# A change to a kernel

A Trainium2 kernel in raw Bass. Each change is traced through the code before it is run; then its result is given, and at the end why.

## The inputs

From the reference program:

~~~python
kernel_name = 'mk_flamingo_gated_d1_seqx_r8_e0e1d5'
~~~

The reference program's inputs, by name, type and shape:

~~~text
x: float32 [32, 64, 512]
ctx_4096: float32 [32, 64, 512]
g_xattn: float32 [1]
g_ffn: float32 [1]
L0_xattn_Wq: float32 [512, 512]
L0_xattn_bq: float32 [512]
L0_xattn_Wk: float32 [512, 512]
L0_xattn_bk: float32 [512]
L0_ffn_W_gate: float32 [512, 8]
L0_ffn_b_gate: float32 [8]
L0_ffn_W_e: float32 [8, 512, 512]
L0_ffn_b_e: float32 [8, 512]
~~~

## The kernel

This version passes the check below. Parts that the changes do not touch are left out, as marked.

~~~python
import concourse.bass as bass
from concourse import mybir
from contextlib import ExitStack
fp32 = mybir.dt.float32
fp32r = mybir.dt.float32r
fp16 = mybir.dt.float16
bf16 = mybir.dt.bfloat16
i32 = mybir.dt.int32
u32 = mybir.dt.uint32
ALU = mybir.AluOpType
ACT = mybir.ActivationFunctionType
AX = mybir.AxisListType
ds = bass.ds
P = 128
B, S, D = 32, 64, 512
E, TOPK = 8, 2
KC = D // P
N = B * S
TJ = 2
GT = TJ * P
GROUPS = N // GT
TILES = N // P
XR = 4
BLOCKS = (TOPK * N - E) // P + E
BU = 4
TURNS = (BLOCKS - 1) // BU
AHEAD = GROUPS - 3
EARLY = (AHEAD * TOPK * GT - E * (P - 1)) // P // BU * BU
CPE = N // P
COLS = (E + 1) * CPE
XU = 2
SCALE = float(D) ** -0.5
EPS = 1e-5
assert GROUPS % 2 == 0 and BLOCKS > TURNS * BU and EARLY >= 3 * BU and BLOCKS - TOPK * N // P < CPE
assert GROUPS == E
def gated_xattn_moe(nc, x, ctx_, g_x, g_f, Wq, bq, Wk, bk, Wg, bg, We, be, out):
# ... lines 37 to 40 left out
    h_dram = nc.dram_tensor("h_dram", [N + P, D], fp32, kind="Internal").ap()
    ids_dram = nc.dram_tensor("ids_dram", [P * COLS, 1], i32, kind="Internal").ap()
# ... lines 43 to 45 left out
    with ctx:
        def sb_in(stack, name, shape, dt):
            return stack.enter_context(nc.sbuf_tensor(name, shape, dt))
        def sem(name):
            return ctx.enter_context(nc.semaphore(name))
        def sb(name, shape, dt):
            return sb_in(ctx, name, shape, dt)
# ... lines 53 to 58 left out
        earlier = sb("earlier", [P, P], bf16)
# ... lines 60 to 64 left out
        half_neg = sb("half_neg", [P, TJ], fp32)
        gates = sb("gates", [P, 2], fp32)
        tanh_g = sb("tanh_g", [P, 2], fp32)
        ffn_gain = sb("ffn_gain", [P, 1], fp32)
        chosen = sb("chosen", [P, TJ, TOPK, E], bf16)
        taken = sb("taken", [P, E], bf16)
        ids = sb("ids", [P, 2, COLS], i32)
        gather_at = sb("gather_at", [P, BU], i32)
        add_at = sb("add_at", [P, BU], i32)
        gate = sb("gate", [1, 1], fp32)
        expert_of = sb("expert_of", [1, BLOCKS], i32)
        column_of = sb("column_of", [1, BLOCKS], i32)
        slot_prod = sb("slot_prod", [P, TJ, TOPK, E], fp32)
        rank_of = sb("rank_of", [P, TJ, TOPK], fp32)
        place = sb("place", [P, TJ, TOPK], fp32)
        place_i = sb("place_i", [P, TJ, TOPK], i32)
        slot_i = sb("slot_i", [P, TJ, TOPK], i32)
        slot_f = sb("slot_f", [P, TJ, TOPK], fp32)
        id_at = sb("id_at", [P, TJ * TOPK], i32)
        token_at = sb("token_at", [P, TJ], i32)
        count_i = sb("count_i", [1, E], i32)
        nblk_i = sb("nblk_i", [1, E], i32)
        nblk = sb("nblk", [1, E], fp32)
# ... lines 88 to 96 left out
        n_past = sb("n_past", [1, BLOCKS], fp32)
# ... lines 98 to 156 left out
        tp = [ctx.enter_context(nc.psum_tensor(f"tp{i}", [P, D], fp32)) for i in range(3)]
        gb = [ctx.enter_context(nc.psum_tensor(f"gb{i}", [P, D], fp32)) for i in range(2)]
        sc = [ctx.enter_context(nc.psum_tensor(f"sc{i}", [P, D], fp32)) for i in range(2)]
        mb = ctx.enter_context(nc.psum_tensor("mb", [P, D], fp32))
# ... lines 161 to 187 left out
        pt_done = sem("pt_done"); pt_evac = sem("pt_evac"); pv_done = sem("pv_done"); x1_ready = sem("x1_ready")
        st2_step = sem("st2_step"); rstd2_done = sem("rstd2_done"); h_ready = sem("h_ready")
        hT_done = sem("hT_done"); hT_evac = sem("hT_evac"); logits_done = sem("logits_done"); mask_step = sem("mask_step")
        mask_ready = sem("mask_ready"); ranks_done = sem("ranks_done"); row_summed = sem("row_summed")
        ranks_read = sem("ranks_read"); slot_step = sem("slot_step"); id_known = sem("id_known"); token_copied = sem("token_copied"); ids_stored = sem("ids_stored"); ids_filled = sem("ids_filled"); empty_stored = sem("empty_stored"); ids_in = sem("ids_in"); terms_done = sem("terms_done"); logits_read = sem("logits_read")
        w_hi_done = sem("w_hi_done"); w_lo_done = sem("w_lo_done")
        count_done = sem("count_done"); route_step = sem("route_step"); lists_known = sem("lists_known")
        row_in = [sem(f"row_in{u}") for u in range(BU)]
        xT_done = sem("xT_done"); xT_hi_done = sem("xT_hi_done"); xT_lo_done = sem("xT_lo_done")
        y_done = sem("y_done"); y_biased = sem("y_biased"); y_ready = sem("y_ready"); added = [sem(f"added{u}") for u in range(BU)]; h_pad_stored = sem("h_pad_stored")
        gather_known = sem("gather_known"); add_known = sem("add_known")
        block = ctx.enter_context(nc.Block())
        @block.sync
        def _(sp):
            sp.dma_start(wq_sb[:, :, :], Wq.rearrange("(p k) x -> p k x", p=P)).then_inc(proj_in, 16)
            sp.dma_start(wk_sb[:, :, :], Wk.rearrange("(p k) x -> p k x", p=P)).then_inc(proj_in, 16)
            sp.dma_start(x_sb[:, 0], x_v[:, 0]).then_inc(x_first[0], 16)
            sp.dma_start(bqk[:, 0, :], bq.rearrange("(p k) -> p k", p=P)).then_inc(bias_in, 16)
            sp.dma_start(bqk[:, 1, :], bk.rearrange("(p k) -> p k", p=P)).then_inc(bias_in, 16)
            sp.dma_start(x_sb[:, 1], x_v[:, 1]).then_inc(x_first[1], 16)
            sp.dma_start(c_sb[:, 0], c_v[:, 0]).then_inc(c_first, 16)
            sp.dma_start(gates[:, 0:1], g_x[None, :].to_broadcast([P, 1])).then_inc(small_in, 16)
# ... lines 210 to 216 left out
            def store_x1(g):
                sp.wait_ge(x1_ready, TJ * g + TJ)
                sp.dma_start(out_v[:, ds(g, 1)], x_sb[:, ds(g % XR, 1)]).then_inc(x1_stored, 16)
            def store_h(g, first):
                sp.wait_ge(h_ready, TJ * g + TJ)
                if not first:
                    sp.wait_ge(h_stored, 16 * g)
                sp.dma_start(h_v[:, ds(g, 1)], h_sb[:, None]).then_inc(h_stored, 16)
            def load_x(g):
                sp.wait_ge(x1_stored, 16 * g + 16)
                sp.wait_ge(x_in, 16 * g + 16)
                sp.dma_start(x_sb[:, ds(g % XR, 1)], x_v[:, ds(g + XR, 1)]).then_inc(x_in, 16)
            def load_c(g, parity):
                sp.wait_ge(pv_done, TJ * g + TJ)
                sp.wait_ge(c_in, 16 * g + 16)
                sp.dma_start(c_sb[:, parity:parity + 1], c_v[:, ds(g + 2, 1)]).then_inc(c_in, 16)
            sp.dma_start(out[N:N + P, :], x.rearrange("b s d -> (b s) d")[0:P, :]).then_inc(pad_stored, 16)
            sp.dma_start(h_dram[N:N + P, :], x.rearrange("b s d -> (b s) d")[0:P, :]).then_inc(h_pad_stored, 16)
            sp.wait_ge(ids_filled, 1)
            sp.dma_start(ids_v, ids[:, 0]).then_inc(empty_stored, 16)
            def load_w(e):
                sp.wait_ge(w_in, 16 * e)
                sp.dma_start(we_raw[:, ds(KC * e, KC), :], we_v[:, ds(KC * e, KC), :]).then_inc(w_in, 16)
            def group(g, parity, first):
                load_w(g + 1)
                store_x1(g)
                load_c(g, parity)
                store_h(g, first)
                load_x(g)
# ... lines 246 to 250 left out
            sp.wait_ge(pad_stored, 16)
            sp.wait_ge(h_pad_stored, 16)
            def load_ids(part, groups):
                sp.wait_ge(ids_stored, 16 * TJ * TOPK * groups)
                sp.dma_start(ids[:, part], ids_v).then_inc(ids_in, 16)
            for g in range(GROUPS - XR, GROUPS):
                if g + 1 < E:
# ... lines 258 to 263 left out
                if g == AHEAD:
                    load_ids(0, AHEAD)
                if g == GROUPS - 2:
                    sp.wait_ge(scores_done, TILES)
                    sp.wait_ge(terms_done, GROUPS)
                    sp.wait_ge(pv_done, TJ * g + TJ)
                    sp.dma_start(be_sb[:, :, :], be[None, :, :].to_broadcast([P, E, D])).then_inc(be_in, 16)
            sp.wait_ge(ids_in, 16)
            load_ids(1, GROUPS)
            for u in range(BU):
                sp.wait_ge(added[u], 16 * ((BLOCKS - 1 - u) // BU + 1))
        @block.scalar
        def _(act):
            def piece_hi(e, k):
                if k == 0:
                    act.wait_ge(w_in, 16 * e + 16)
                nc.scalar.copy(we_hi[:, ds(KC * e + k, 1), :], we_raw[:, ds(KC * e + k, 1), :]).then_inc(w_hi_done, 1)
            act.wait_ge(small_in, 64)
            nc.scalar.activation(tanh_g[:, :], gates[:, :], ACT.Tanh).then_inc(tanh_done, 1)
            for c in range(KC):
                act.wait_ge(m_done, c + 1)
                nc.scalar.copy(m_hi[:, c], m_ps[c][:, :]).then_inc(m_hi_done, 1)
            def evac_a(g, j):
                act.wait_ge(aT_done, TJ * g + j + 1)
                nc.scalar.copy(aT_hi[:, :, j * P:(j + 1) * P], tpv[a_tp[j]]).then_inc(aT_hi_done, 1)
            def evac_g(g, c):
                act.wait_ge(g_done, KC * g + c + 1)
                nc.scalar.activation(gT[:, c], gb[c % 2][:, 0:GT], ACT.Identity,
                                     bias=w_vec[:, c:c + 1]).then_inc(g_evac, 1)
            for j in range(TJ):
                evac_a(0, j)
            act.wait_ge(vec_evac, 1)
            for c in range(KC):
                evac_g(0, c)
            act.wait_ge(const_done, 1)
            def group(g, first, last, ahead):
                for j in range(TJ):
                    act.wait_ge(cT_done, TJ * g + j + 1)
                    nc.scalar.copy(cT[:, j], tpv[c_tp[j]]).then_inc(cT_evac, 1)
                for j in range(TJ):
                    act.wait_ge(neg_done, TJ * g + j + 1)
                    for r0 in (0, S):
                        rr = slice(r0, r0 + S)
                        e = nc.scalar.activation(p_sb[rr, j, r0:r0 + S], s_sb[rr, j], ACT.Exp,
                                                 bias=neg_peak[rr, j:j + 1], scale=SCALE,
                                                 accum_out=exp_sum[rr, j:j + 1])
                    e.then_inc(exp_done, 1)
                if not last:
                    evac_g(g + 1, 0)
                    evac_g(g + 1, 1)
                piece_hi(g, 0)
                if not first:
                    evac_h(g - 1)
                if not last:
                    evac_g(g + 1, 2)
                piece_hi(g, 1)
                for j in range(TJ):
                    act.wait_ge(pt_done, TJ * g + j + 1)
                    nc.scalar.copy(p_sb[:, j], sc[j][:, P:2 * P]).then_inc(pt_evac, 1)
                piece_hi(g, 2)
                if not last:
                    evac_g(g + 1, 3)
                if ahead:
                    for j in range(TJ):
                        evac_a(g + 2, j)
                piece_hi(g, 3)
            def evac_h(g, banks=[tpv[t] for t in h_tp]):
                for j in range(TJ):
                    act.wait_ge(hT_done, TJ * g + j + 1)
                    nc.scalar.copy(hT[:, j], banks[j]).then_inc(hT_evac, 1)
            for j in range(TJ):
                evac_a(1, j)
            group(0, True, False, True)
            with act.Fori(1, GROUPS - 2) as g:
                group(g, False, False, True)
            group(GROUPS - 2, False, False, False)
            group(GROUPS - 1, False, True, False)
            def block_hi(b, u):
                act.wait_ge(xT_done, b + 1)
                nc.scalar.copy(xT_hi[:, u % XU], tbv[u % XU]).then_inc(xT_hi_done, 1)
            for u in range(BU):
                block_hi(u, u)
                if u == 2:
                    evac_h(GROUPS - 1, last_hv)
            with act.Fori(1, TURNS) as i:
                for u in range(BU):
                    block_hi(i * BU + u, u)
            for b in range(TURNS * BU, BLOCKS):
                block_hi(b, b % BU)
        @block.vector
        def _(dve):
            nc.vector.memset(half_neg[:, :], -0.5).then_inc(filled, 1)
            nc.vector.memset(ident[:, :], 1.0).then_inc(filled, 1)
            nc.vector.memset(ones_b[:, :], 1.0).then_inc(filled, 1)
            nc.vector.memset(earlier[:, :], 1.0).then_inc(filled, 1)
            nc.vector.memset(p_sb[:, :, :], 0.0).then_inc(const_done, 1)
            nc.vector.memset(ones8[:, :], 1.0)
            nc.vector.memset(early[:, :], 0.0)
            nc.vector.memset(taken[:, :], 0.0).then_inc(mask_step, 1)
            def stats1(q, g):
                for j in range(TJ):
                    nc.vector.bn_stats(st1[:, j], x_sb[:, ds(g % XR, 1), j]).then_inc(st1_step, 1)
                dve.drain()
                for j in range(TJ):
                    nc.vector.bn_aggr(mv1[:, j], st1[:, j]).then_inc(st1_step, 1)
                dve.wait_ge(st1_step, 5 * q + 4)
                nc.vector.tensor_scalar(ve1[:, :], mv1[:, :, 1], EPS, None, ALU.add).then_inc(st1_step, 1)
            def norm1(q, g, first):
                dve.wait_ge(rstd1_done, q + 1)
                for j in range(TJ):
                    if not first:
                        dve.wait_ge(aT_done, TJ * (q - 1) + j + 1)
                    nc.vector.tensor_scalar(a_sb[:, j], x_sb[:, ds(g % XR, 1), j], mv1[:, j, 0:1],
                                            rstd1[:, j:j + 1], ALU.subtract, ALU.mult).then_inc(a_ready, 1)
            def lo_a(g, j):
                dve.wait_ge(aT_hi_done, TJ * g + j + 1)
                t = slice(j * P, (j + 1) * P)
                nc.vector.tensor_tensor(aT_lo[:, :, t], tpv[a_tp[j]], aT_hi[:, :, t].bitcast(fp32),
                                        ALU.subtract).then_inc(aT_lo_done, 1)
            def row_terms(g, first):
                if first:
                    dve.wait_ge(a_ready, TJ)
                else:
                    dve.drain()
                for j in range(TJ):
                    nc.vector.scalar_tensor_tensor(a_sb[:, j], a_sb[:, j], 1.0, u_rows[:, :], ALU.mult, ALU.mult,
                                                   accum_out=row_sum[:, j:j + 1]).then_inc(row_summed, 1)
                dve.wait_ge(row_summed, TJ * g + TJ)
                nc.vector.tensor_scalar(row_term[:, :], row_sum[:, :], bb[:, 0:1], None, ALU.add).then_inc(terms_done, 1)
            SS = 5
            def read_ranks(g):
                dve.wait_ge(ranks_done, g + 1)
                nc.vector.tensor_tensor(slot_prod[:, :, :, :], chosen[:, :, :, :],
                                        rk_ps[:, :, None, :].to_broadcast([P, TJ, TOPK, E]),
                                        ALU.mult).then_inc(ranks_read, 1)
            def slots(g, first):
                b0 = SS * g
                dve.wait_ge(ranks_read, g + 1)
                nc.vector.tensor_reduce(rank_of[:, :, :], slot_prod[:, :, :, :], AX.X, ALU.add).then_inc(slot_step, 1)
                dve.wait_ge(slot_step, b0 + 1)
                nc.vector.scalar_tensor_tensor(place[:, :, :], best_f[:, :, :], float(CPE * P), rank_of[:, :, :],
                                               ALU.mult, ALU.add).then_inc(slot_step, 1)
                dve.wait_ge(slot_step, b0 + 2)
                nc.vector.tensor_copy(place_i[:, :, :], place[:, :, :]).then_inc(slot_step, 1)
                dve.wait_ge(slot_step, b0 + 3)
                nc.vector.tensor_scalar(slot_i[:, :, :], place_i[:, :, :], P - 1, None,
                                        ALU.bitwise_and).then_inc(slot_step, 1)
                nc.vector.tensor_scalar(place[:, :, :], place[:, :, :], 1.0 / P, None, ALU.mult)
                dve.wait_ge(slot_step, b0 + 4)
                nc.vector.tensor_copy(slot_f[:, :, :], slot_i[:, :, :]).then_inc(slot_step, 1)
                dve.wait_ge(slot_step, b0 + 5)
                if not first:
                    dve.wait_ge(ids_stored, 16 * TJ * TOPK * g)
                nc.vector.scalar_tensor_tensor(id_at[:, :].rearrange("p (j c) -> p j c", c=TOPK), slot_f[:, :, :],
                                               COLS - 1.0 / P, place[:, :, :], ALU.mult, ALU.add).then_inc(id_known, 1)
            dve.wait_ge(x_first[0], 16)
            stats1(0, 0)
# ... lines 421 to 442 left out
            def soft(g, j):
                dve.wait_ge(scores_done, TJ * g + j + 1)
                if j == 0:
                    dve.wait_ge(terms_done, g + 1)
                for r0 in (0, S):
                    rr = slice(r0, r0 + S)
                    nc.vector.tensor_scalar(s_sb[rr, j], sc[j][rr, r0:r0 + S], row_term[rr, j:j + 1], None,
                                            ALU.add, ALU.max, accum_out=peak[rr, j:j + 1]).then_inc(peak_done, 1)
                dve.wait_ge(peak_done, 2 * (TJ * g + j + 1))
                nc.vector.tensor_scalar(neg_peak[:, j:j + 1], peak[:, j:j + 1], -SCALE, None,
                                        ALU.mult).then_inc(neg_done, 1)
            MS = 8
            def masks(g):
                b0 = MS * g + 1
                dve.wait_ge(logits_done, g + 1)
                nc.vector.tensor_tensor(logit[:, :, :], l_ps, bg_sb[:, None, :].to_broadcast([P, TJ, E]),
                                        ALU.add).then_inc(logits_read, 1)
                dve.drain()
                for j in range(TJ):
                    nc.vector.max(best[:, j], logit[:, j]).then_inc(mask_step, 1)
                dve.drain()
                for j in range(TJ):
                    nc.vector.max_index(best_at[:, j], best[:, j], logit[:, j]).then_inc(mask_step, 1)
                dve.wait_ge(mask_step, b0 + 4)
                nc.vector.tensor_copy(best_f[:, :, :], best_at[:, :, 0:TOPK]).then_inc(mask_step, 1)
                dve.wait_ge(mask_step, b0 + 5)
                nc.vector.tensor_tensor(chosen[:, :, :, :], iota_e[:, None, None, :].to_broadcast([P, TJ, TOPK, E]),
                                        best_f[:, :, :, None].to_broadcast([P, TJ, TOPK, E]),
                                        ALU.is_equal).then_inc(mask_step, 1)
                dve.wait_ge(mask_step, b0 + 6)
                nc.vector.tensor_tensor(mask[:, :, :], chosen[:, :, 0], chosen[:, :, 1], ALU.add).then_inc(mask_ready, 1)
            def taken_more(g):
                b0 = MS * g + 1
                nc.vector.tensor_tensor(taken[:, :], taken[:, :], mask[:, 0], ALU.add).then_inc(mask_step, 1)
                dve.wait_ge(mask_step, b0 + 7)
                nc.vector.tensor_tensor(taken[:, :], taken[:, :], mask[:, 1], ALU.add).then_inc(mask_step, 1)
            def norm2(g, first):
                dve.wait_ge(rstd2_done, g + 1)
                if not first:
                    dve.wait_ge(hT_done, TJ * g)
                    dve.wait_ge(h_stored, 16 * g)
                for j in range(TJ):
                    nc.vector.tensor_scalar(h_sb[:, j], x_sb[:, ds(g % XR, 1), j], mv2[:, j, 0:1],
                                            rstd2[:, j:j + 1], ALU.subtract, ALU.mult).then_inc(h_ready, 1)
            def after(n):
                dve.wait_ge(route_step, n)
            def lists(part):
                r0, b0, b1, late = (0, 0, EARLY, 0) if part == 0 else (16, EARLY, BLOCKS, 1)
                nb = b1 - b0
                b_shape = [1, nb, E]
                dve.wait_ge(count_done, part + 1)
                nc.vector.tensor_scalar(count_i[:, :], cnt_ps, float((P - 1) * late), None,
                                        ALU.add).then_inc(route_step, 1)
                after(r0 + 1)
                nc.vector.tensor_scalar(nblk_i[:, :], count_i[:, :], P.bit_length() - 1, None,
# ... lines 498 to 505 left out
                nc.vector.tensor_tensor_scan(blk_end[:, :], ones8[0:1, :], nblk[:, :], 0.0, ALU.mult,
                                             ALU.add).then_inc(route_step, 1)
                nc.vector.tensor_scalar(stride[:, :], nblk[:, :], -1.0, float(CPE), ALU.mult,
                                        ALU.add).then_inc(route_step, 1)
                after(r1 + 2)
                if late:
                    nc.vector.tensor_tensor(stride2[:, :], stride[:, :], early[:, 1:E + 1],
                                            ALU.add).then_inc(route_step, 1)
                    after(r1 + 3)
                    nc.vector.tensor_tensor(stride[:, :], stride2[:, :], early[:, 0:E],
                                            ALU.subtract).then_inc(route_step, 1)
                r2 = r1 + 2 + 2 * late
                nc.vector.tensor_tensor(past[:, 0:nb, :], iota_b[:, 0:nb, None].to_broadcast(b_shape),
                                        blk_end[:, None, :].to_broadcast(b_shape), ALU.is_ge).then_inc(route_step, 1)
                after(r2 + 1)
                nc.vector.tensor_tensor(skip[:, 0:nb, :], past[:, 0:nb, :], stride[:, None, :].to_broadcast(b_shape),
                                        ALU.mult).then_inc(route_step, 1)
                nc.vector.tensor_reduce(n_past[:, 0:nb], past[:, 0:nb, :], AX.X, ALU.add).then_inc(route_step, 1)
                after(r2 + 3)
                nc.vector.tensor_scalar(expert_of[:, b0:b1], n_past[:, 0:nb], float(E - 1), None,
                                        ALU.min).then_inc(lists_known, 1)
                nc.vector.tensor_reduce(skipped[:, 0:nb], skip[:, 0:nb, :], AX.X, ALU.add).then_inc(route_step, 1)
                nc.vector.tensor_scalar(column0[:, 0:nb], iota_b[:, 0:nb], early[:, 0:1], float(COLS * part),
                                        ALU.add, ALU.add).then_inc(route_step, 1)
                after(r2 + 5)
                nc.vector.tensor_tensor(column_of[:, b0:b1], column0[:, 0:nb], skipped[:, 0:nb],
                                        ALU.add).then_inc(lists_known, 1)
                if not late:
                    nc.vector.tensor_tensor(blk_first[:, :], blk_end[:, :], nblk[:, :], ALU.subtract).then_inc(route_step, 1)
                    nc.vector.tensor_scalar(early_end[:, :], blk_end[:, :], float(EARLY), None,
                                            ALU.min).then_inc(route_step, 1)
                    after(r2 + 7)
                    nc.vector.tensor_scalar(early_first[:, :], blk_first[:, :], float(EARLY), None,
                                            ALU.min).then_inc(route_step, 1)
                    after(r2 + 8)
                    nc.vector.tensor_tensor(early[:, 0:E], early_end[:, :], early_first[:, :],
                                            ALU.subtract).then_inc(route_step, 3)
            def group(g, first, last, ahead, second=False, ranked=True):
                for j in range(TJ):
                    soft(g, j)
                if ranked:
                    slots(g - 2, isinstance(g, int) and g == 2)
                if not first:
                    norm2(g - 1, second)
                if ahead:
                    if first:
                        dve.wait_ge(x_first[2], 16)
                    else:
                        dve.wait_ge(x_in, 16 * g)
                    stats1(g + 2, g + 2)
                if not last:
                    row_terms(g + 1, False)
                dve.wait_ge(exp_done, TJ * g + TJ)
                nc.vector.reciprocal(exp_inv[:, :], exp_sum[:, :]).then_inc(inv_done, 1)
                if ahead:
                    norm1(g + 2, g + 2, False)
                dve.wait_ge(inv_done, g + 1)
                nc.vector.tensor_scalar(att_gain[:, :], exp_inv[:, :], tanh_g[:, 0:1], None,
                                        ALU.mult).then_inc(att_gain_done, 1)
                if not first:
                    masks(g - 1)
                if isinstance(g, int) and g == AHEAD + 1:
                    lists(0)
                if ahead:
                    for j in range(TJ):
                        lo_a(g + 2, j)
                if not first:
                    read_ranks(g - 1)
                    taken_more(g - 1)
                dve.wait_ge(att_gain_done, g + 1)
                for j in range(TJ):
                    dve.wait_ge(pv_done, TJ * g + j + 1)
                    nc.vector.scalar_tensor_tensor(x_sb[:, ds(g % XR, 1), j], sc[j][:, :], att_gain[:, j:j + 1],
                                                   x_sb[:, ds(g % XR, 1), j], ALU.mult, ALU.add).then_inc(x1_ready, 1)
                dve.drain()
                for j in range(TJ):
                    nc.vector.bn_stats(st2[:, j], x_sb[:, ds(g % XR, 1), j]).then_inc(st2_step, 1)
                dve.drain()
                for j in range(TJ):
                    nc.vector.bn_aggr(mv2[:, j], st2[:, j]).then_inc(st2_step, 1)
                dve.wait_ge(st2_step, 5 * g + 4)
                nc.vector.tensor_scalar(ve2[:, :], mv2[:, :, 1], EPS, None, ALU.add).then_inc(st2_step, 1)
            group(0, True, False, True, ranked=False)
            group(1, False, False, True, second=True, ranked=False)
# ... lines 590 to 594 left out
            dve.wait_ge(gain_done, 1)
            dve.wait_ge(lists_known, 2)
            dve.wait_ge(x1_stored, 16 * (GROUPS - 2))
            def block_lo(b, u):
                dve.wait_ge(xT_hi_done, b + 1)
                nc.vector.tensor_tensor(xT_lo[:, u % XU], tbv[u % XU], xT_hi[:, u % XU].bitcast(fp32),
                                        ALU.subtract).then_inc(xT_lo_done, 1)
            def block_y(b, u, first, done=None):
                e = dve.value_load(expert_of[0:1, ds(b, 1)], min_val=0, max_val=E - 1)
                dve.wait_ge(y_done, b + 1)
                nc.vector.tensor_tensor(y_raw[:, u], yb[u][:, :], be_sb[:, ds(e, 1), :], ALU.add).then_inc(y_biased, 1)
                if not first:
                    dve.wait_ge(added[u], done)
                dve.wait_ge(y_biased, b + 1)
                nc.vector.tensor_scalar(y_sb[:, u], y_raw[:, u], 0.0, ffn_gain[:, 0:1], ALU.max,
                                        ALU.mult).then_inc(y_ready, 1)
            block_lo(0, 0)
            for b in range(2 * BU):
# ... lines 613 to 636 left out
        def _(pool):
            def piece_lo(e, k):
                n = KC * e + k
                pool.wait_ge(w_hi_done, n + 1)
                nc.gpsimd.tensor_tensor(we_lo[:, ds(n, 1), :], we_raw[:, ds(n, 1), :],
                                        we_hi[:, ds(n, 1), :].bitcast(fp32), ALU.subtract).then_inc(w_lo_done, 1)
            def rstd(q, steps, var_eps, rstd_, done):
                pool.wait_ge(steps, 5 * q + 5)
                nc.gpsimd.tensor_tensor(rstd_[:, :], var_eps[:, :], half_neg[:, :], ALU.pow).then_inc(done, 1)
            nc.gpsimd.memset(gate[:, :], 0.0)
            pool.wait_ge(filled, 4)
# ... lines 648 to 654 left out
            nc.gpsimd.iota(iota_b[:, :], [[1, BLOCKS]], base=0, channel_multiplier=0,
                           allow_small_or_imprecise_dtypes=True).then_inc(const_done, 1)
            nc.gpsimd.iota(token[:, :], [[P, TILES]], base=0, channel_multiplier=1).then_inc(const_done, 1)
            nc.gpsimd.iota(ids[:, 0], [[0, COLS]], base=N, channel_multiplier=1).then_inc(ids_filled, 1)
            rstd(1, st1_step, ve1, rstd1, rstd1_done)
            def store_ids(g, first):
                pool.wait_ge(id_known, g + 1)
                if first:
                    pool.wait_ge(empty_stored, 16)
                    pool.wait_ge(const_done, 6)
                else:
                    pool.wait_ge(ids_stored, 16 * TJ * TOPK * g)
                nc.gpsimd.tensor_copy(token_at[:, :], token[:, ds(TJ * g, TJ)]).then_inc(token_copied, 1)
                pool.wait_ge(token_copied, g + 1)
                nc.gpsimd.tensor_tensor(gate[:, :], gate[:, :], gate[:, :], ALU.add)
                for n in range(TJ * TOPK):
                    pool.indirect_dma_start(out=ids_dram, out_offset=bass.IndirectOffsetOnAxis(ap=id_at[:, n:n + 1], axis=0),
                                            in_=token_at[:, n // TOPK:n // TOPK + 1], in_offset=None).then_inc(ids_stored, 16)
            def group(g, ahead, ranked, first=False):
                if ahead:
                    rstd(g + 2, st1_step, ve1, rstd1, rstd1_done)
                if ranked:
                    store_ids(g - 2, first)
                for k in range(KC - 1):
                    piece_lo(g, k)
                rstd(g, st2_step, ve2, rstd2, rstd2_done)
                piece_lo(g, KC - 1)
            group(0, True, False)
            group(1, True, False)
            group(2, True, True, first=True)
            with pool.Fori(3, GROUPS - 2) as g:
                group(g, True, True)
            group(GROUPS - 2, False, True)
            def gather(b, u):
                known = h_dram[0:AHEAD * GT, :] if isinstance(b, int) and b < EARLY else h_dram
                pool.indirect_dma_start(out=rows[:, u, :], out_offset=None, in_=known,
                                        in_offset=bass.IndirectOffsetOnAxis(ap=gather_at[:, u:u + 1], axis=0)
                                        ).then_inc(row_in[u], 16)
            def add(b, u):
                pool.indirect_dma_start(out=out, out_offset=bass.IndirectOffsetOnAxis(ap=add_at[:, u:u + 1], axis=0),
                                        in_=y_sb[:, u, :], in_offset=None, compute_op=ALU.add).then_inc(added[u], 16)
            def pick(b, u, at, known):
                c = pool.value_load(column_of[0:1, ds(b, 1)], min_val=0, max_val=2 * COLS - 1)
                nc.gpsimd.tensor_copy(at[:, u:u + 1], flat_ids[:, ds(c, 1)]).then_inc(known, 1)
            flat_ids = ids[:, :, :].rearrange("p t c -> p (t c)")
            def turn(b, u, before, more):
                v = (u + 1) % BU
                pick(b, u, add_at, add_known)
                if more:
                    pool.wait_ge(xT_done, b + 2)
                    pick(b + BU + 1, v, gather_at, gather_known)
                    pool.wait_ge(gather_known, b + BU + 2)
                pool.wait_ge(add_known, b + 1)
                pool.wait_ge(y_ready, b + 1)
                if before is not None:
                    pool.wait_ge(added[(u - 1) % BU], before)
                nc.gpsimd.tensor_tensor(gate[:, :], gate[:, :], gate[:, :], ALU.add)
                add(b, u)
                if more:
                    gather(b + BU + 1, v)
            pool.wait_ge(lists_known, 2)
            pool.wait_ge(ids_in, 16)
            pool.wait_ge(h_stored, 16 * AHEAD)
            for u in range(BU):
                pick(u, u, gather_at, gather_known)
            pool.wait_ge(gather_known, BU)
            pool.wait_ge(g_done, KC * GROUPS)
            for u in range(BU):
                gather(u, u)
            store_ids(GROUPS - 3, False)
            for k in range(KC - 1):
                piece_lo(GROUPS - 1, k)
            rstd(GROUPS - 1, st2_step, ve2, rstd2, rstd2_done)
            piece_lo(GROUPS - 1, KC - 1)
            pool.wait_ge(xT_done, 1)
            pick(BU, 0, gather_at, gather_known)
            pool.wait_ge(gather_known, BU + 1)
            gather(BU, 0)
            store_ids(GROUPS - 2, False)
            pool.wait_ge(x1_stored, 16 * GROUPS)
            pool.wait_ge(pad_stored, 16)
            for b in range(EARLY - BU - 1):
                turn(b, b % BU, 16 * ((b - 1) // BU + 1) if b else None, True)
                if b == 4:
                    store_ids(GROUPS - 1, False)
            pool.wait_ge(lists_known, 4)
            pool.wait_ge(ids_in, 32)
            pool.wait_ge(h_stored, 16 * GROUPS)
            pool.wait_ge(h_pad_stored, 16)
            for b in range(EARLY - BU - 1, 2 * BU):
                turn(b, b % BU, 16 * ((b - 1) // BU + 1), True)
            with pool.Fori(2, TURNS - 1) as i:
                for u in range(BU):
                    turn(i * BU + u, u, 16 * i + 16 * ((u - 1) // BU + 1), True)
            for b in range((TURNS - 1) * BU, BLOCKS):
                turn(b, b % BU, 16 * ((b - 1) // BU + 1), b + BU + 1 < BLOCKS)
            for u in range(BU):
                pool.wait_ge(added[u], 16 * ((BLOCKS - 1 - u) // BU + 1))
        @block.tensor
        def _(pe):
            def chunks4(dst, src, done):
                for k in range(KC):
                    t = nc.tensor.transpose(dst[:, k * P:(k + 1) * P], src(k), ident[:, :])
                t.then_inc(done, 1)
            def product3(dst, k3, k_hi, k_lo, rhs_hi, rhs_lo):
                for k in range(k3):
                    nc.tensor.matmul(dst, k_hi(k), rhs_hi(k), start=(k == 0), stop=False)
                    nc.tensor.matmul(dst, k_hi(k), rhs_lo(k), start=False, stop=False)
                    last = nc.tensor.matmul(dst, k_lo(k), rhs_hi(k), start=False, stop=(k == k3 - 1))
                return last
# ... lines 765 to 781 left out
            def transpose_a(g, j):
                pe.wait_ge(a_ready, TJ * g + j + 1)
                chunks4(tp[a_tp[j]], lambda k: a_sb[:, j, k * P:(k + 1) * P], aT_done)
            def product_g(g, c, first):
                if not first or c >= 2:
                    pe.wait_ge(g_evac, KC * g + c - 1)
                cc = slice(c * P, (c + 1) * P)
                product3(gb[c % 2][:, 0:GT], KC, lambda k: m_hi[:, k, cc], lambda k: m_lo[:, k, cc],
                         lambda k: aT_hi[:, k, :], lambda k: aT_lo[:, k, :]).then_inc(g_done, 1)
# ... lines 791 to 800 left out
            def transpose_h(g, banks=[tp[t] for t in h_tp]):
                for j in range(TJ):
                    pe.wait_ge(h_ready, TJ * g + j + 1)
                    chunks4(banks[j], lambda k: h_sb[:, j, k * P:(k + 1) * P], hT_done)
            def logits(g, first):
                pe.wait_ge(hT_evac, TJ * g + TJ)
                if not first:
                    pe.wait_ge(ranks_read, g)
                for j in range(TJ):
                    for k in range(KC):
                        m = nc.tensor.matmul(l_ps[:, j], hT[:, j, k, :], wg_sb[:, k, :], start=(k == 0), stop=(k == KC - 1))
                m.then_inc(logits_done, 1)
            def ranks(g):
                pe.wait_ge(mask_ready, g + 1)
                pe.wait_ge(logits_read, g + 1)
                nc.tensor.matmul(rk_ps[:, 0], earlier[:, :], mask[:, 0], start=True, stop=False)
                m = nc.tensor.matmul(rk_ps[:, 0], ones_b[:, :], taken[:, :], start=False, stop=True)
                nc.tensor.matmul(rk_ps[:, 1], earlier[:, :], mask[:, 1], start=True, stop=False)
                nc.tensor.matmul(rk_ps[:, 1], ones_b[:, :], mask[:, 0], start=False, stop=False)
                return nc.tensor.matmul(rk_ps[:, 1], ones_b[:, :], taken[:, :], start=False, stop=True)
            def counts(g, read):
                pe.wait_ge(logits_read, read)
                pe.wait_ge(ranks_read, read - 1)
                pe.wait_ge(mask_step, 8 * g + 9)
                nc.tensor.matmul(cnt_full_ps, ones_b[:, :], taken[:, :], start=True, stop=True).then_inc(count_done, 1)
            def group(g, parity, first, last, ahead, second=False):
                if first:
                    pe.wait_ge(c_first, 16)
                else:
                    pe.wait_ge(c_in, 16 * g)
                if not last:
                    pe.wait_ge(aT_lo_done, TJ * (g + 1) + 1)
                for j in range(TJ):
                    chunks4(tp[c_tp[j]], lambda k: c_sb[:, parity, j, k * P:(k + 1) * P], cT_done)
                pe.wait_ge(g_evac, KC * g + KC)
                for j in range(TJ):
                    pe.wait_ge(cT_evac, TJ * g + j + 1)
                    if not first:
                        pe.wait_ge(x1_ready, TJ * (g - 1) + j + 1)
                    for k in range(KC):
                        m = nc.tensor.matmul(sc[j][:, 0:P], gT[:, k, j * P:(j + 1) * P], cT[:, j, k, :],
                                             start=(k == 0), stop=(k == KC - 1))
                    m.then_inc(scores_done, 1)
                if not last:
                    pe.wait_ge(aT_lo_done, TJ * (g + 1) + TJ)
                    product_g(g + 1, 0, False)
                    product_g(g + 1, 1, False)
                if not first:
                    transpose_h(g - 1)
                if not last:
                    product_g(g + 1, 2, False)
                if not first:
                    logits(g - 1, second)
                for j in range(TJ):
                    pe.wait_ge(exp_done, TJ * g + j + 1)
                    nc.tensor.transpose(sc[j][:, P:2 * P], p_sb[:, j], ident[:, :]).then_inc(pt_done, 1)
                if not last:
                    product_g(g + 1, 3, False)
                if ahead:
                    for j in range(TJ):
                        transpose_a(g + 2, j)
                if isinstance(g, int) and g == AHEAD + 1:
                    counts(AHEAD - 1, g)
                    pe.wait_ge(route_step, 1)
                if not first:
                    ranks(g - 1).then_inc(ranks_done, 1)
                for j in range(TJ):
                    pe.wait_ge(pt_evac, TJ * g + j + 1)
                    nc.tensor.matmul(sc[j][:, :], p_sb[:, j], c_sb[:, parity, j, :], start=True, stop=True).then_inc(pv_done, 1)
# ... lines 870 to 877 left out
            def transpose_rows(b, u, arrived):
                pe.wait_ge(row_in[u], arrived)
                chunks4(tb[u % XU], lambda k: rows[:, u, k * P:(k + 1) * P], xT_done)
            def block_product(b, u, first):
                e = pe.value_load(expert_of[0:1, ds(b, 1)], min_val=0, max_val=E - 1)
                pe.wait_ge(xT_lo_done, b + 1)
                if not first:
                    pe.wait_ge(y_biased, b - BU + 1)
                product3(yb[u][:, :], KC, lambda k: xT_hi[:, u % XU, k, :], lambda k: xT_lo[:, u % XU, k, :],
                         lambda k: we_hi[:, ds(e * KC + k, 1), :], lambda k: we_lo[:, ds(e * KC + k, 1), :]).then_inc(y_done, 1)
            pe.wait_ge(lists_known, 2)
            pe.wait_ge(w_lo_done, E * KC)
            pe.wait_ge(x1_ready, TILES)
            transpose_rows(0, 0, 16)
            for b in range(2 * BU):
# ... lines 893 to 900 left out
                if b == 4:
                    pe.wait_ge(ranks_read, GROUPS)
                    counts(GROUPS - 1, GROUPS)
            pe.wait_ge(lists_known, 4)
            with pe.Fori(2, TURNS) as i:
                for u in range(BU):
# ... lines 907 to 912 left out
_INS = ["x", "ctx_4096", "g_xattn", "g_ffn", "L0_xattn_Wq", "L0_xattn_bq", "L0_xattn_Wk", "L0_xattn_bk",
        "L0_ffn_W_gate", "L0_ffn_b_gate", "L0_ffn_W_e", "L0_ffn_b_e"]
def kernel(**inputs):
# ... lines 916 to 921 left out
    for name in _INS:
        a = _np.ascontiguousarray(inputs[name])
        arrays[f"in_{name}"] = a
        args.append(nc.dram_tensor(f"in_{name}", a.shape, _mybir.dt.from_np(a.dtype), kind="ExternalInput").ap())
    out = nc.dram_tensor("out_rows", (N + P, D), _mybir.dt.float32, kind="ExternalOutput").ap()
# ... lines 927 to 930 left out
~~~

## The check

Each version is built for the chip and then run in the instruction-level simulator with its race detector on. The run must end, and the outputs must be finite and agree with the reference within bounds. A version can fail by a data race, a semaphore race, a deadlock, NaN or inf, wrong values, a read of memory that it has not written, or a refusal by the build. The simulator fills memory that was never written with NaN and refuses most reads of bytes that still belong to an earlier tile.

## Change 1, to the kernel above

~~~diff
--- before.py
+++ after.py
@@ -71,9 +71,10 @@
         ids = sb("ids", [P, 2, COLS], i32)
         gather_at = sb("gather_at", [P, BU], i32)
         add_at = sb("add_at", [P, BU], i32)
-        gate = sb("gate", [1, 1], fp32)
+        gate = sb("gate", [1, 2], fp32)
         expert_of = sb("expert_of", [1, BLOCKS], i32)
         column_of = sb("column_of", [1, BLOCKS], i32)
+        same = sb("same", [1, BU - 1, BLOCKS], i32)
         slot_prod = sb("slot_prod", [P, TJ, TOPK, E], fp32)
         rank_of = sb("rank_of", [P, TJ, TOPK], fp32)
         place = sb("place", [P, TJ, TOPK], fp32)
@@ -194,9 +195,12 @@
         count_done = sem("count_done"); route_step = sem("route_step"); lists_known = sem("lists_known")
         row_in = [sem(f"row_in{u}") for u in range(BU)]
         xT_done = sem("xT_done"); xT_hi_done = sem("xT_hi_done"); xT_lo_done = sem("xT_lo_done")
-        y_done = sem("y_done"); y_biased = sem("y_biased"); y_ready = sem("y_ready"); added = [sem(f"added{u}") for u in range(BU)]; h_pad_stored = sem("h_pad_stored")
+        y_done = sem("y_done"); y_biased = sem("y_biased"); y_ready = sem("y_ready"); first_known = sem("first_known"); rows_free = sem("rows_free"); gated = sem("gated"); added = [sem(f"added{u}") for u in range(BU)]; h_pad_stored = sem("h_pad_stored")
         gather_known = sem("gather_known"); add_known = sem("add_known")
         block = ctx.enter_context(nc.Block())
+        flat_ids = ids[:, :, :].rearrange("p t c -> p (t c)")
+        def before(b):
+            return [(b - 1 - w) // BU + 1 for w in range(BU)]
         @block.sync
         def _(sp):
             sp.dma_start(wq_sb[:, :, :], Wq.rearrange("(p k) x -> p k x", p=P)).then_inc(proj_in, 16)
@@ -270,6 +274,18 @@
                     sp.dma_start(be_sb[:, :, :], be[None, :, :].to_broadcast([P, E, D])).then_inc(be_in, 16)
             sp.wait_ge(ids_in, 16)
             load_ids(1, GROUPS)
+            def clear(b, u, counts):
+                for d in range(1, BU):
+                    w = (u - d) % BU
+                    s = sp.value_load(same[0:1, d - 1, ds(b, 1)], min_val=0, max_val=1)
+                    sp.wait_ge(added[w], 16 * counts[w] - 16 * s)
+                sp.sem_inc(rows_free, 1)
+            sp.wait_ge(lists_known, 4)
+            with sp.Fori(2, TURNS) as i:
+                for u in range(BU):
+                    clear(i * BU + u, u, [i + n for n in before(u)])
+            for b in range(TURNS * BU, BLOCKS):
+                clear(b, b % BU, before(b))
             for u in range(BU):
                 sp.wait_ge(added[u], 16 * ((BLOCKS - 1 - u) // BU + 1))
         @block.scalar
@@ -341,15 +357,31 @@
             def block_hi(b, u):
                 act.wait_ge(xT_done, b + 1)
                 nc.scalar.copy(xT_hi[:, u % XU], tbv[u % XU]).then_inc(xT_hi_done, 1)
-            for u in range(BU):
-                block_hi(u, u)
-                if u == 2:
+            def pick(b, u, at, known):
+                c = act.value_load(column_of[0:1, ds(b, 1)], min_val=0, max_val=2 * COLS - 1)
+                nc.scalar.copy(at[:, u:u + 1], flat_ids[:, ds(c, 1)]).then_inc(known, 1)
+            def picks(b, u, count, ahead=True):
+                if ahead:
+                    pick(b + BU, u, gather_at, gather_known)
+                if count is not None:
+                    act.wait_ge(added[u], 16 * count)
+                pick(b, u, add_at, add_known)
+            act.wait_ge(lists_known, 2)
+            act.wait_ge(ids_in, 16)
+            for b in range(2 * BU):
+                block_hi(b, b % BU)
+                if b == 2:
                     evac_h(GROUPS - 1, last_hv)
-            with act.Fori(1, TURNS) as i:
+                picks(b, b % BU, 1 if b >= BU else None, b > 0)
+            act.wait_ge(lists_known, 4)
+            act.wait_ge(ids_in, 32)
+            with act.Fori(2, TURNS - 1) as i:
                 for u in range(BU):
                     block_hi(i * BU + u, u)
-            for b in range(TURNS * BU, BLOCKS):
+                    picks(i * BU + u, u, i)
+            for b in range((TURNS - 1) * BU, BLOCKS):
                 block_hi(b, b % BU)
+                picks(b, b % BU, b // BU, b + BU < BLOCKS)
         @block.vector
         def _(dve):
             nc.vector.memset(half_neg[:, :], -0.5).then_inc(filled, 1)
@@ -524,9 +556,14 @@
                 after(r2 + 3)
                 nc.vector.tensor_scalar(expert_of[:, b0:b1], n_past[:, 0:nb], float(E - 1), None,
                                         ALU.min).then_inc(lists_known, 1)
+                dve.wait_ge(lists_known, 2 * part + 1)
                 nc.vector.tensor_reduce(skipped[:, 0:nb], skip[:, 0:nb, :], AX.X, ALU.add).then_inc(route_step, 1)
                 nc.vector.tensor_scalar(column0[:, 0:nb], iota_b[:, 0:nb], early[:, 0:1], float(COLS * part),
                                         ALU.add, ALU.add).then_inc(route_step, 1)
+                for d in range(1, BU):
+                    b2 = max(b0, BU - 1)
+                    nc.vector.tensor_tensor(same[:, d - 1, b2:b1], expert_of[:, b2:b1], expert_of[:, b2 - d:b1 - d],
+                                            ALU.is_equal)
                 after(r2 + 5)
                 nc.vector.tensor_tensor(column_of[:, b0:b1], column0[:, 0:nb], skipped[:, 0:nb],
                                         ALU.add).then_inc(lists_known, 1)
@@ -543,8 +580,6 @@
             def group(g, first, last, ahead, second=False, ranked=True):
                 for j in range(TJ):
                     soft(g, j)
-                if ranked:
-                    slots(g - 2, isinstance(g, int) and g == 2)
                 if not first:
                     norm2(g - 1, second)
                 if ahead:
@@ -559,6 +594,8 @@
                 nc.vector.reciprocal(exp_inv[:, :], exp_sum[:, :]).then_inc(inv_done, 1)
                 if ahead:
                     norm1(g + 2, g + 2, False)
+                if ranked:
+                    slots(g - 2, isinstance(g, int) and g == 2)
                 dve.wait_ge(inv_done, g + 1)
                 nc.vector.tensor_scalar(att_gain[:, :], exp_inv[:, :], tanh_g[:, 0:1], None,
                                         ALU.mult).then_inc(att_gain_done, 1)
@@ -666,19 +703,20 @@
                     pool.wait_ge(ids_stored, 16 * TJ * TOPK * g)
                 nc.gpsimd.tensor_copy(token_at[:, :], token[:, ds(TJ * g, TJ)]).then_inc(token_copied, 1)
                 pool.wait_ge(token_copied, g + 1)
-                nc.gpsimd.tensor_tensor(gate[:, :], gate[:, :], gate[:, :], ALU.add)
+                nc.gpsimd.tensor_tensor(gate[:, 0:1], gate[:, 0:1], gate[:, 0:1], ALU.add)
                 for n in range(TJ * TOPK):
                     pool.indirect_dma_start(out=ids_dram, out_offset=bass.IndirectOffsetOnAxis(ap=id_at[:, n:n + 1], axis=0),
                                             in_=token_at[:, n // TOPK:n // TOPK + 1], in_offset=None).then_inc(ids_stored, 16)
             def group(g, ahead, ranked, first=False):
                 if ahead:
                     rstd(g + 2, st1_step, ve1, rstd1, rstd1_done)
+                piece_lo(g, 0)
+                piece_lo(g, 1)
                 if ranked:
                     store_ids(g - 2, first)
-                for k in range(KC - 1):
-                    piece_lo(g, k)
                 rstd(g, st2_step, ve2, rstd2, rstd2_done)
-                piece_lo(g, KC - 1)
+                piece_lo(g, 2)
+                piece_lo(g, 3)
             group(0, True, False)
             group(1, True, False)
             group(2, True, True, first=True)
@@ -693,22 +731,23 @@
             def add(b, u):
                 pool.indirect_dma_start(out=out, out_offset=bass.IndirectOffsetOnAxis(ap=add_at[:, u:u + 1], axis=0),
                                         in_=y_sb[:, u, :], in_offset=None, compute_op=ALU.add).then_inc(added[u], 16)
-            def pick(b, u, at, known):
+            def pick(b, u):
                 c = pool.value_load(column_of[0:1, ds(b, 1)], min_val=0, max_val=2 * COLS - 1)
-                nc.gpsimd.tensor_copy(at[:, u:u + 1], flat_ids[:, ds(c, 1)]).then_inc(known, 1)
-            flat_ids = ids[:, :, :].rearrange("p t c -> p (t c)")
-            def turn(b, u, before, more):
+                nc.gpsimd.tensor_copy(gather_at[:, u:u + 1], flat_ids[:, ds(c, 1)]).then_inc(first_known, 1)
+            def turn(b, u, more):
                 v = (u + 1) % BU
-                pick(b, u, add_at, add_known)
+                if not (isinstance(b, int) and b == 0):
+                    pool.wait_ge(gated, b)
                 if more:
-                    pool.wait_ge(xT_done, b + 2)
-                    pick(b + BU + 1, v, gather_at, gather_known)
-                    pool.wait_ge(gather_known, b + BU + 2)
+                    pool.wait_ge(gather_known, b + 1)
                 pool.wait_ge(add_known, b + 1)
                 pool.wait_ge(y_ready, b + 1)
-                if before is not None:
-                    pool.wait_ge(added[(u - 1) % BU], before)
-                nc.gpsimd.tensor_tensor(gate[:, :], gate[:, :], gate[:, :], ALU.add)
+                if isinstance(b, int) and b < 2 * BU:
+                    if b:
+                        pool.wait_ge(added[(b - 1) % BU], 16 * ((b - 1) // BU + 1))
+                else:
+                    pool.wait_ge(rows_free, b - 2 * BU + 1)
+                nc.gpsimd.tensor_tensor(gate[:, 1:2], gate[:, 1:2], gate[:, 1:2], ALU.add).then_inc(gated, 1)
                 add(b, u)
                 if more:
                     gather(b + BU + 1, v)
@@ -716,8 +755,8 @@
             pool.wait_ge(ids_in, 16)
             pool.wait_ge(h_stored, 16 * AHEAD)
             for u in range(BU):
-                pick(u, u, gather_at, gather_known)
-            pool.wait_ge(gather_known, BU)
+                pick(u, u)
+            pool.wait_ge(first_known, BU)
             pool.wait_ge(g_done, KC * GROUPS)
             for u in range(BU):
                 gather(u, u)
@@ -727,14 +766,14 @@
             rstd(GROUPS - 1, st2_step, ve2, rstd2, rstd2_done)
             piece_lo(GROUPS - 1, KC - 1)
             pool.wait_ge(xT_done, 1)
-            pick(BU, 0, gather_at, gather_known)
-            pool.wait_ge(gather_known, BU + 1)
+            pick(BU, 0)
+            pool.wait_ge(first_known, BU + 1)
             gather(BU, 0)
             store_ids(GROUPS - 2, False)
             pool.wait_ge(x1_stored, 16 * GROUPS)
             pool.wait_ge(pad_stored, 16)
             for b in range(EARLY - BU - 1):
-                turn(b, b % BU, 16 * ((b - 1) // BU + 1) if b else None, True)
+                turn(b, b % BU, True)
                 if b == 4:
                     store_ids(GROUPS - 1, False)
             pool.wait_ge(lists_known, 4)
@@ -742,12 +781,12 @@
             pool.wait_ge(h_stored, 16 * GROUPS)
             pool.wait_ge(h_pad_stored, 16)
             for b in range(EARLY - BU - 1, 2 * BU):
-                turn(b, b % BU, 16 * ((b - 1) // BU + 1), True)
+                turn(b, b % BU, True)
             with pool.Fori(2, TURNS - 1) as i:
                 for u in range(BU):
-                    turn(i * BU + u, u, 16 * i + 16 * ((u - 1) // BU + 1), True)
+                    turn(i * BU + u, u, True)
             for b in range((TURNS - 1) * BU, BLOCKS):
-                turn(b, b % BU, 16 * ((b - 1) // BU + 1), b + BU + 1 < BLOCKS)
+                turn(b, b % BU, b + BU + 1 < BLOCKS)
             for u in range(BU):
                 pool.wait_ge(added[u], 16 * ((BLOCKS - 1 - u) // BU + 1))
         @block.tensor
~~~

### Trace

1. Diff in order.
   - `gate` grows to [1, 2]. New `same` is [1, 3, 39] i32.
   - New semaphores are `first_known`, `rows_free` and `gated`. `flat_ids` moves up, and `before(b)` is a helper.
   - SP gains `clear` for b = 8..38, reading `same`, waiting on `added` and incrementing `rows_free`.
   - ACT takes over most picks, writing `gather_at` and `add_at`.
   - DVE `lists` gains a wait and three `same` writes. `slots` moves after `norm1`.
   - Pool `store_ids` uses gate column 0 and moves behind two `piece_lo`.
   - Pool `turn` loses its picks and waits on `gated`, `gather_known`, `add_known` and `rows_free`. Pool keeps picks 0..4 under `first_known`.

2. Constants: GROUPS 8, BLOCKS 39, TURNS 9, AHEAD 5, EARLY 12, COLS 144. SBUF growth is under 500 bytes per partition.

3. Who writes `same` before SP reads it? Part 0 has b2 = 3 and writes columns 3..11. Part 1 has b2 = 12 and writes 12..38, reading `expert_of[12-d:39-d]`, which reaches back into part 0's entries. SP reads columns 8..38 only, so columns 0..2 are never read. The new `dve.wait_ge(lists_known, 2 * part + 1)` covers the fresh `expert_of`. The writes carry no increment. SP waits `lists_known` 4, whose fourth increment sits on the later `column_of` write on the same engine, and the Trainium skill's TensorE page calls VectorE's queue strict FIFO. Integer compare into SBUF is legal. `route_step` counts do not change.

4. `rows_free` count: SP increments once per b from 8: Fori(2, 9) gives 8..35, the tail 36..38. Pool at b = 8 waits 1, at b = 38 waits 31. In the loop `before(0)` = [0,0,0,0] and i = 2 give 2 in every slot; directly, (7-w)//4+1 is 2 for each w. For u = 1, [1,0,0,0] + 2 = [3,2,2,2], which is right for b = 9.

5. Does the relaxed wait leave unsafe adds in flight? With s = 1 the wait on slot w drops to one add fewer, leaving only block b-d outstanding. Equal experts hold different tokens, so real rows are disjoint. Block b-4 shares slot u: ACT waits `added[u]` before rewriting `add_at[u]`, and `add_known` gates the add. Older blocks are covered by the remaining counts.

6. Pad rows: `ids` is filled with N + partition, so pad entries all name out[N+p]. Trailing blocks beyond the last real one clamp to expert 7, get `same` = 1, and their adds may overlap on those rows. The DMA page warns that overlapping accumulates can lose additions. Those rows lie beyond the N real rows, and the pads' values have no token. Whether the detector reports two such adds from one Pool queue cannot be read from the code. The four `ids_dram` scatters in `store_ids` go out with no wait between them, but to distinct rows, so they do not settle it. This stays an open risk of B.

7. Can `added[w]` at a reduced target be met by the wrong increments? Add k+1 on a slot is issued only after ACT saw add k complete through `act.wait_ge(added[u], 16 * count)`. Counts: b = 4..7 use 1, loop uses i, tail b = 32 uses 8. Thus two adds never share one semaphore in flight.

8. `gather_at`: Pool picks blocks 0..4; ACT `picks(b)` for b ≥ 1 picks block b+4. Turn b gathers b+5, which is ACT's pick number b+1, matching `wait_ge(gather_known, b + 1)`. Turn 0 gathers 5 from picks(1); turn 33 gathers 38 from picks(34), the last. The overwrite of `gather_at[u]` follows `xT_done` ≥ b+1, by which block b was gathered and transposed. `rows` slot b+1 is free too, because picks(b+1) follows `xT_done` b+2.

9. Late data: picks(8) selects block 12, and ACT waits `lists_known` 4 and `ids_in` 32 before the loop. Pool waits for all h before turn 7 gathers block 12. picks(7) selects 11, still early. ACT copies i32 of at most 2175, exact in its fp32 compute. ACT reads SBUF legally.

10. Deadlock in the block phase: ACT picks(4) waits add 0. Turn 0 needs picks(1) and `add_known` 1, both earlier on ACT, and VectorE's `y_ready` 1, behind ACT's block_hi(1). Generally picks(b) waits add b-4, needing picks(b-3) and block_hi(b-4). SP's `clear(b)` needs adds below b. `store_ids(7)` follows turn 4's add; `ids_in` 32 then needs DVE's slots(7) before DVE stalls on `xT_hi_done` 9. The placement of slots and lists in DVE's `b` loop is left out; nothing printed puts it too late.

11. Moved `slots`: it still precedes `masks(g-1)`, which rewrites `best_f`, and `read_ranks(g-1)`, which rewrites `slot_prod`. It waits for `ids_stored` from Pool group g-1. Can the two earlier `piece_lo` form a loop? Pool group 6 needs piece_hi(6, 1), after evac_h(5) and evac_g(7, 2). Those need norm2(5), early in DVE group 6, and lo_a(7) from DVE group 5. Weights for e = 6 are loaded under `if g + 1 < E` (body left out), ahead of SP's `load_ids(0, AHEAD)`. No cycle shows.

12. Gate: the memset covers both columns. Successive column-1 additions are separated by `pool.wait_ge(gated, b)`, with b = 0 following the memset through the `const_done` wait in `store_ids`. Column 0 stays with `store_ids`, whose additions are separated by its `token_copied` wait. `gated` counts one per turn, so turn b's wait is exact.

13. Weighing: counts, slot reuse and ordering close. The riskiest new access is the add overlapping another of the same expert; for real rows the `same` compare and the `added[w]` waits close it. Pad rows and the unseen DVE loop placement remain as possible, not certain, failures. The forecast is a pass with moderate confidence.

Verdict before the run: it passes the check (chance of passing: 72 in 100).

### Result

The version failed with a data race.

~~~text
RaceCondition: Single-core race (core 0)
READ(out_rows) without proper synchronization with prior op WRITE(out_rows) that updates added3 to 144, but this READ only waited on added3 >= 128. Both are SDMA packets (numbered per (queue, engine) ring, over the whole run, in the order their producers registered them): prior is packet #106 on SWDGE queue 0 (qPoolDynamic) engine 1; current is packet #107 on SWDGE queue 0 (qPoolDynamic) engine 1: same ring (engine 1), but no packet from #106 up to (not including) #107 carries DMB, and a bit on the later packet itself orders nothing before it. Remedy: DMB on the earlier packet (or one between  [cut]
Prior Instruction I-3055 :  PL DMACopy out=[dt.float32@out_rows_set:[[512, 2176], [1, 512]]] in=[dt.float32@y_sb_set+1536:[[2048, 128], [1, 512]], dt.int32@add_at_set+3:[[4, 128], [1, 1]], R[Pool_last_index_3053]] queue=qPoolDynamic mode=Copy oob_is_err=True cce_op=AluOpType.add single_packet=False ant_dge_precooked=False  update:S[added3]+=16
Current Instruction I-3063 :  PL DMACopy out=[dt.float32@out_rows_set:[[512, 2176], [1, 512]]] in=[dt.float32@y_sb_set:[[2048, 128], [1, 512]], dt.int32@add_at_set:[[4, 128], [1, 1]], R[Pool_last_index_3061]] queue=qPoolDynamic mode=Copy oob_is_err=True cce_op=AluOpType.add single_packet=False ant_dge_precooked=False  update:S[added0]+=16
~~~

## Trying a fix

Step 6 found this: `added3` at 144 belongs to block 35, the read to block 36 on `added0`. `same` = 1 cut `clear(36)` from 144 to 128, although clamped trailing blocks share pad rows. Unclamped `n_past` must yield 0 for them.

~~~diff
--- before.py
+++ after.py
@@ -563,5 +563,5 @@
                 for d in range(1, BU):
                     b2 = max(b0, BU - 1)
-                    nc.vector.tensor_tensor(same[:, d - 1, b2:b1], expert_of[:, b2:b1], expert_of[:, b2 - d:b1 - d],
+                    nc.vector.tensor_tensor(same[:, d - 1, b2:b1], n_past[:, b2 - b0:nb], expert_of[:, b2 - d:b1 - d],
                                             ALU.is_equal)
                 after(r2 + 5)
~~~

A trailing block has `n_past` = 8 while `expert_of` never exceeds 7, so its `same` is 0 and all earlier adds are awaited. Real blocks keep their comparison, and only an expert's last block has pads. `after(r2 + 3)` covers `n_past`. Slices hold 9 and 27 entries. Risks are the mixed fp32 and i32 inputs and a hidden later fault; counts and space stay unchanged. Chance of passing: 86 in 100.

The patched version ran through, but was refused by a rule of the check.

~~~text
negative_wait: it waits on a semaphore against a negative constant, or a register that may be negative, for which a chip waits for ever: leave such a wait out: ['SP_tmp_201', 'SP_tmp_221', 'SP_tmp_241', 'SP_tmp_266', 'SP_tmp_286', 'SP_tmp_306', 'SP_tmp_327', 'SP_tmp_347', 'SP_tmp_367', 'SP_tmp_388', 'SP_tmp_408', 'SP_tmp_428', 'SP_tmp_447', 'SP_tmp_463', 'SP
loaded_wait: it waits on a semaphore against a value that is loaded from memory and that nothing bounds; a chip waits for ever on a negative one: load it with value_load(min_val=, max_val=), which asserts them, or wait against max(value, 0): ['SP_tmp_201', 'SP_tmp_221', 'SP_tmp_241', 'SP_tmp_266', 'SP_tmp_286', 'SP_tmp_306', 'SP_tmp_327', 'SP_tmp_347', 'SP_tmp_367', 'SP_tmp_388', 'SP_tmp_408', 'SP_tmp_428', 'SP_tmp_447', 'SP_tmp_463', 'SP
~~~

### A second try, on top of the first

The first try's race no longer shows: the version ran through, and a rule that the race hid now refuses it. `negative_wait` and `loaded_wait` both list SP registers; both lists are cut. The only printed SP waits against a loaded value are those in `clear`: `16 * counts[w] - 16 * s`. For b = 8 the counts are 2, so the true least target is 32 - 16 = 16. The check nevertheless does not accept this subtraction of a loaded value as bounded, likely because `- 16 * s` is negative on its own. Change 1 brought that form in. The target can be formed by only adding a bounded, nonnegative load. VectorE can store 16 - 16 * `same`, and SP can add it to `16 * (counts[w] - 1)`. Both loop and tail call `clear`, so one place mends both.

~~~diff
--- before.py
+++ after.py
@@ -278,6 +278,6 @@
                 for d in range(1, BU):
                     w = (u - d) % BU
-                    s = sp.value_load(same[0:1, d - 1, ds(b, 1)], min_val=0, max_val=1)
-                    sp.wait_ge(added[w], 16 * counts[w] - 16 * s)
+                    s = sp.value_load(same[0:1, d - 1, ds(b, 1)], min_val=0, max_val=16)
+                    sp.wait_ge(added[w], 16 * (counts[w] - 1) + s)
                 sp.sem_inc(rows_free, 1)
             sp.wait_ge(lists_known, 4)
@@ -565,4 +565,6 @@
                     nc.vector.tensor_tensor(same[:, d - 1, b2:b1], n_past[:, b2 - b0:nb], expert_of[:, b2 - d:b1 - d],
                                             ALU.is_equal)
+                dve.drain()
+                nc.vector.tensor_scalar(same[:, :, b2:b1], same[:, :, b2:b1], -16.0, 16.0, ALU.mult, ALU.add)
                 after(r2 + 5)
                 nc.vector.tensor_tensor(column_of[:, b0:b1], column0[:, 0:nb], skipped[:, 0:nb],
~~~

Equality now stores 0 and inequality 16, so every target equals the former one while each added term is nonnegative. The drain orders the comparisons before the in-place rewrite, as between `bn_stats` and `bn_aggr`; the later `lists_known` increment still covers it. The counts of `route_step` stay unchanged. The main risk is that the rule still does not recognise the bound of the loaded value, or that the list's cut part holds other waits. Chance of passing: 77 in 100.

The patched version passed the check.

The run confirms that the patched version, which was not run on a chip, passes the check. The first try's patch cures the race for the check. The second try's patch keeps every wait target and only quiets the rule on its form. None of the SP form, the drain and the rewrite is proven needed alone. Given up is the overlap of trailing blocks' adds with earlier adds; real blocks of one expert keep theirs.

## Why change 1 failed

The deciding rule, in the message and on the Trainium skill's DMA page, is that one ring does not order a later DMA's read after an earlier DMA's write; the wait for completion does. Before the change, every `add` but the first waited for the previous block's full count, whatever the expert.

The second refusal has a rule of its own: a wait target built from a loaded value must be provably nonnegative, since a chip waits for ever on a negative one. Here the true targets were never negative, so this was a matter of form.

By the DMA page a chip can lose an addition between overlapping accumulates, but here only in pad rows beyond the N token rows, so the result should be unharmed; not run, and the lines after `out` are left out.

On a chip. Only the checker objects to this; by the code and the pages no harm to the result on a chip follows (not run).

The trace in hindsight. Step 6 had the cause in hand and then left it open: "Whether the detector reports two such adds from one Pool queue cannot be read from the code." It had just cited the page saying that overlapping accumulates can lose additions, and that page also denies order on one queue.

From block 8 on, change 1 gave up the old `turn`'s wait just where `same` is 1. Step 13 then closed the real rows only and ranked the pads as merely possible.

Steps 4 and 7 recount the targets but not the form of `16 * counts[w] - 16 * s`, which subtracts a loaded value; the second run refused that.

Step 3 takes a strict FIFO queue as proof that the `same` writes, which carry no increment, are complete when `lists_known` reaches 4, and the increment on the later `column_of` write does cover them. In the patched version the last write of `same` still carries no increment, so that was not what failed here.

To carry over. When a change replaces an unconditional wait between accumulating DMAs by a test that their rows differ, run the test on filler blocks: a clamped index can make them look like a distinct-row case while they share pad rows. Keep a wait target built from a loaded value provably nonnegative, for example by adding a bounded, nonnegative term or by waiting against max(value, 0).
